# A change to a kernel

A Trainium2 kernel in raw Bass. Each change is traced through the code before it is run; then its result is given, and at the end why.

## The inputs

From the reference program:

~~~python
kernel_name = 'mk_adaln_d2_jaxref_r8_7abfa1'
~~~

The reference program's inputs, by name, type and shape:

~~~text
L0_attn_x: float32 [1, 1024, 256]
L0_attn_Wq: float32 [256, 256]
L0_attn_bq: float32 [256]
L0_attn_Wk: float32 [256, 256]
L0_attn_bk: float32 [256]
L0_attn_Wv: float32 [256, 256]
L0_attn_bv: float32 [256]
L0_attn_Wg: float32 [256, 256]
L0_attn_bg: float32 [256]
L0_attn_Wo: float32 [256, 256]
L0_attn_bo: float32 [256]
L0_ffn_gate_W_packed: int32 [2048, 128]
L0_ffn_gate_scales: float32 [2048, 8]
L0_ffn_up_W_packed: int32 [2048, 128]
L0_ffn_up_scales: float32 [2048, 8]
L0_ffn_down_W_packed: int32 [256, 1024]
L0_ffn_down_scales: float32 [256, 64]
L0_c: float32 [1, 256]
L0_wmod: float32 [256, 1536]
L1_attn_Wq: float32 [256, 256]
L1_attn_bq: float32 [256]
L1_attn_Wk: float32 [256, 256]
L1_attn_bk: float32 [256]
L1_attn_Wv: float32 [256, 256]
L1_attn_bv: float32 [256]
L1_attn_Wo: float32 [256, 256]
L1_attn_bo: float32 [256]
L1_ffn_ln1_w: float32 [256]
L1_ffn_ln2_w: float32 [256]
L1_ffn_Wq: float32 [256, 256]
L1_ffn_Wk: float32 [256, 256]
L1_ffn_Wv: float32 [256, 256]
L1_ffn_Wo: float32 [256, 256]
L1_ffn_A: float32 [256, 16]
L1_ffn_B: float32 [16, 1024]
L1_ffn_W_in_base: float32 [1024, 256]
L1_ffn_W_up_base: float32 [1024, 256]
L1_ffn_W_down: float32 [256, 1024]
L1_c: float32 [1, 256]
L1_wmod: float32 [256, 1536]
~~~

## The kernel

This version passes the check below. Parts that the changes do not touch are left out, as marked.

~~~python
from contextlib import ExitStack
import numpy as np
import concourse.bass as bass
from concourse import mybir
ALU = mybir.AluOpType
ACT = mybir.ActivationFunctionType
AX = mybir.AxisListType.X
F32 = mybir.dt.float32
F32R = mybir.dt.float32r
BF16 = mybir.dt.bfloat16
I32 = mybir.dt.int32
U16 = mybir.dt.uint16
P = 128
T = 1024
D = 256
H = 16
DH = D // H
NT = T // P
KC = D // P
HALF = 512
NH = T // HALF
CHUNK = 64
F0, F1 = 2048, 1024
FC = (F0 // P, F1 // P)
FC_BASE = (0, F0 // P)
R = 16
# ... lines 27 to 40 stand in the diff
def is_diag(c, kt):
    return kt // 4 == c
WT_BANK = (6, 7, 6, 7, 6, 6, 7, 0, 1, 6, 7, 0)
# ... lines 44 to 93 stand in the diff
    ctx = ExitStack()
    with ctx:
        def sb(name, shape, dt=F32):
            return ctx.enter_context(nc.sbuf_tensor(name, shape, dt))
        def sem(name):
            return ctx.enter_context(nc.semaphore(name))
        def overlay(*groups):
            made, most, size = [], 0, {F32: 4, F32R: 4, I32: 4, BF16: 2, U16: 2}
            for group in groups:
                with ExitStack() as e:
                    made.append([e.enter_context(nc.sbuf_tensor(*x)) for x in group])
                most = max(most, sum(int(np.prod(x[1][1:])) * size[x[2]] for x in group))
            sb("hold_" + groups[0][0][0], [P, most // 4], F32)
# ... lines 107 to 121 left out
        (wmod0, raw0), (wmod1,), (parts, vp), (b_hi, m_hi) = overlay(
            [("wmod0", [P, KC, 1536], F32), ("raw0", [P, 5, KC, D], F32)],
            [("wmod1", [P, KC, 1536], F32)],
            [("parts", [P, 2, 3, T], BF16), ("vp", [P, NT, H, 32], F32)],
            [("b_hi", [P, F1], F32R), ("m_hi", [P, T], F32R)])
        raw = sb("raw", [P, 4, KC, D])
        ((packed, wf_hi, wf_lo, wd, nib, sgn, dbl, r16, gl, it, it_hi, it_lo), (_, v1, g, qT, cum, km), (nat,),
         (qr, kr)) = overlay(
            [("packed", [P, 3 * F0], I32), ("wf_hi", [P, 2, 6 * P], F32R), ("wf_lo", [P, 2, 6 * P], F32R),
             ("wd", [P, 2, 6 * P], F32), ("nib", [P, 2, 3 * P], U16), ("sgn", [P, 2, 3 * P], U16),
             ("dbl", [P, 2, 3 * P], BF16), ("r16", [P, 3 * P], U16), ("gl", [P, 2, HALF], F32),
             ("it", [P, 2, HALF], F32), ("it_hi", [P, 2, HALF], F32R), ("it_lo", [P, 2, HALF], F32R)],
# ... lines 134 to 136 left out
            [("qr", [P, H, T], BF16), ("kr", [P, H, T], BF16)])
        (qk,), (pt,), (parts3,) = overlay([("qk", [P, NT, 2 * D], F32)], [("pt", [P, 4, 2, HALF], F32)],
                                          [("parts3", [P, 2, 3, T], BF16)])
        part_sets = [[parts[:, 0], parts[:, 1], other[:, 0], other[:, 1]] for other in (parts2, parts3)]
        t1 = sb("t1", [P, 2, HALF])
        t2 = sb("t2", [P, 2, HALF])
# ... lines 143 to 147 left out
        rope_c = sb("rope_c", [P, 2, NT, DH])
        rope_s = sb("rope_s", [P, 2, NT, DH])
# ... lines 150 to 164 left out
        ident = sb("ident", [P, P])
        identb = sb("identb", [P, P], BF16)
        ones = sb("ones", [P, P])
        bd = sb("bd", [P, VW])
# ... lines 169 to 178 stand in the diff
        a_rep = sb("a_rep", [P, KC, 96])
        a_hi = sb("a_hi", [P, KC, 96], F32R)
        a_lo = sb("a_lo", [P, KC, 96], F32R)
        woa = sb("woa", [P, KC, 96])
        b_raw = sb("b_raw", [P, F1])
        psum = ctx.enter_context(nc.psum_tensor("psum", [P, 8, HALF], F32))
        bank = [psum[:, i, :] for i in range(8)]
        scr = nc.dram_tensor("parts_scratch", [4, P, 3, T], BF16, kind="Internal").ap()
        names = """ld_x ld_vec ld_wmod0 ld_wmod0b ld_raw0 ld_bias ld_rope ld_packed ld_scales ld_wmod1
# ... lines 188 to 195 left out
            qt sp_h sp_r sp_m sp_l pw qr_ld0 qr_ld1 qr_ld2 qr_ld3 vp_e
            p1_s p1_mx m_max m_step m_t m_c m_ld0 m_ld1 s2 ex pv ob ot at_r
# ... lines 198 to 201 left out
        S = {n: sem(n) for n in names}
        block = ctx.enter_context(nc.Block())
        @block.sync
        def _(sp):
            def load(dst, src, s):
                sp.dma_start(dst, src).then_inc(S[s], 16)
# ... lines 208 to 210 left out
            for i, n in enumerate(["L0_c", "L1_c"]):
                load(vrow[2 * i:2 * i + 2, :], a[n].rearrange("o (c p) -> (o c) p", p=P), "ld_vec")
            for i, n in enumerate(["L0_attn_bo", "L1_attn_bv", "L1_attn_bo", "L1_ffn_ln1_w", "L1_ffn_ln2_w"]):
# ... lines 214 to 216 left out
            for i, n in enumerate("qkvgo"):
# ... lines 218 to 238 left out
            for i, n in enumerate("qkvo"):
                load(raw[:, i], a[f"L1_attn_W{n}"].rearrange("(o p) k -> p o k", p=P), "ld_raw1")
            load(a_nat[:, :, :], a["L1_ffn_A"].rearrange("(o p) r -> p o r", p=P), "ld_a")
            sp.wait_ge(S["b_zero"], 1)
            for i in range(3):
                load(b_raw[32 * i:32 * i + R, :], a["L1_ffn_B"], "ld_b")
            sp.wait_ge(S["mod_mm"], 2)
            load(wmod1[:, :, :], a["L1_wmod"].rearrange("(c p) n -> p c n", p=P), "ld_wmod1")
# ... lines 247 to 278 stand in the diff
                         a[f"L1_ffn_{n}"][f * P:(f + 1) * P, :], f"nat{f}")
                load(nat[:, 2 * F0 + f * D:2 * F0 + (f + 1) * D].rearrange("p (o k) -> p o k", o=KC),
                     a["L1_ffn_W_down"][:, f * P:(f + 1) * P].rearrange("(o p) k -> p o k", p=P), f"nat{f}")
            xout = out.rearrange("o (t p) d -> p (o t) d", p=P)
            for v in range(4):
                sp.wait_ge(S["x_upd"], 12 + v + 1)
                sp.dma_start(xout[:, 2 * v:2 * v + 2, :], x[:, 2 * v:2 * v + 2, :]).then_inc(S["out_done"], 16)
            sp.wait_ge(S["out_done"], 64)
        @block.tensor
        def _(pe):
            def mm3(dst, st_hi, st_lo, mv_hi, mv_lo, first, last):
                pe.matmul(dst, st_hi, mv_hi, start=first, stop=False)
                pe.matmul(dst, st_hi, mv_lo, start=False, stop=False)
                return pe.matmul(dst, st_lo, mv_hi, start=False, stop=last)
# ... lines 293 to 301 left out
            def layer_norm(n):
                for u in range(4):
                    half, dt = divmod(u, 2)
# ... lines 305 to 311 left out
            def token_major(t, dst, c0, c1):
                for kc in range(KC):
                    m = mm3(dst, h_hi[:, kc, t * P:(t + 1) * P], h_lo[:, kc, t * P:(t + 1) * P],
                            w_hi[:, kc, c0:c1], w_lo[:, kc, c0:c1], kc == 0, kc == KC - 1)
                return m
            def attention_transposes(k):
                for u in range(4):
                    half, dt = divmod(u, 2)
# ... lines 320 to 324 left out
            def out_projection(k):
                for u in range(4):
                    half, dt = divmod(u, 2)
# ... lines 328 to 526 left out
            for w in range(8):
                dt, is_k, half = w // 4, (w // 2) % 2, w % 2
# ... lines 529 to 531 left out
                for j in range(4):
                    c0 = is_k * D + dt * P
                    m = pe.transpose(bank[w % 4][:, j * P:(j + 1) * P], qk[:, 4 * half + j, c0:c0 + P], ident[:, :])
                m.then_inc(S["qt"], 1)
            def attention(l):
                pe.wait_ge(S["sp_r"], 8 * l + 8)
                pe.wait_ge(S["vp_e"], 8 * l + 8)
                pe.wait_ge(S["kr_ones"], 1)
                pe.wait_ge(S["const_ok"], 1)
                def bank_free(before):
                    if before is None:
# ... lines 543 to 600 stand in the diff
                                          start=kt == 0, stop=kt == 4 * c + 3)
                        m.then_inc(S["pv"], 2)
                    elif what == "out":
                        n = 8 * l + i
                        pe.wait_ge(S["ob"], n + 1)
                        bank_free(at[1])
# ... lines 607 to 613 stand in the diff
            for i in range(2):
                pe.wait_ge(S["at_e"], 4 + i + 1)
                weight(9 + i, raw[:, i])
            out_projection(1)
# ... lines 618 to 642 left out
            for w in range(8):
                dt, is_k, half = w // 4, (w // 2) % 2, w % 2
# ... lines 645 to 647 left out
                tok = slice(half * HALF, (half + 1) * HALF)
                for kc in range(KC):
                    c0 = is_k * D + dt * P
                    m = mm3(bank[w % 4][:, :], w_hi[:, kc, c0:c0 + P], w_lo[:, kc, c0:c0 + P],
                            h_hi[:, kc, tok], h_lo[:, kc, tok], kc == 0, kc == KC - 1)
                m.then_inc(S["qt"], 1)
# ... lines 654 to 681 left out
        def _(act):
# ... lines 683 to 689 left out
            def layer_norm_mod(n):
                l, second = divmod(n, 2)
                act.wait_ge(S["mod_ok"], (1, 2, 3, 3)[n])
                for u in range(4):
                    half, dt = divmod(u, 2)
                    act.wait_ge(S["ln_t"], 4 * n + u + 1)
                    act.activation(hT[:, dt, half * HALF:(half + 1) * HALF], bank[u][:, :], ACT.Identity,
                                   scale=onep[:, l, 6 * second + 2 + dt:6 * second + 3 + dt],
                                   bias=mod[:, l, 6 * second + dt:6 * second + dt + 1]).then_inc(S["ln_f"], 1)
            def attention_out(k):
                for u in range(4):
                    half, dt = divmod(u, 2)
                    act.wait_ge(S["att_t"], 4 * k + u + 1)
                    b, dst = bank[(6, 7, 0, 1)[u]], attT[k][:, dt, half * HALF:(half + 1) * HALF]
                    if k == 1:
                        q = act.activation(dst, b[:, :], ACT.Identity, bias=vec[:, 3, dt:dt + 1])
                    else:
                        q = act.copy(dst, b[:, :])
                    q.then_inc(S["at_e"], 1)
            def projected(k):
                act.wait_ge(S["mod_ok"], k + 2)
                for u in range(4):
                    half, dt = divmod(u, 2)
                    act.wait_ge(S["wo_m"], 4 * k + u + 1)
                    act.activation(y[:, dt, half * HALF:(half + 1) * HALF], bank[2 + u][:, :], ACT.Identity,
                                   scale=gate[:, k, 4 + dt:5 + dt], bias=gbo[:, k, dt:dt + 1]).then_inc(S["ysem"], 1)
            def v_copy(l):
                for t in range(NT):
# ... lines 718 to 720 left out
                    act.copy(vp[:, t, :, 0:DH], bank[5 + 2 * (t % 2)][:, 0:D].rearrange("p (h d) -> p h d", h=H)
                             ).then_inc(S["vp_e"], 1)
            def split(l):
                def middle(w):
                    act.wait_ge(S["sp_r"], 8 * l + w + 1)
                    n, half = divmod(w, 2)
                    act.copy(part_sets[l][n][:, (1, 2)[n % 2], half * HALF:(half + 1) * HALF], rest[:, w % 2, :]
                             ).then_inc(S["sp_m"], 1)
                for w in range(9):
                    if w < 8:
                        n, half = divmod(w, 2)
                        act.wait_ge(S["qt"], 8 * l + w + 1)
                        if l == 1:
                            act.wait_ge(S["pw"], 16 * (n + 1))
                        act.copy(part_sets[l][n][:, (0, 1)[n % 2], half * HALF:(half + 1) * HALF], bank[w % 4][:, :]
# ... lines 736 to 738 left out
            def mlp_operand_hi(u):
                half, dt = divmod(u, 2)
                act.wait_ge(S["h_f"], u + 1)
                act.copy(h_hi[:, dt, half * HALF:(half + 1) * HALF], t2[:, u % 2, :]).then_inc(S["h_hi_s"], 1)
# ... lines 743 to 751 stand in the diff
                        b = 4 + 2 * at[0]
                        act.activation(pt[:, n % 4, :, 0:w], psum[:, b:b + 2, 0:w], ACT.Exp, scale=0.25
                                       ).then_inc(S["ex"], 1)
# ... lines 755 to 770 stand in the diff
            def mlp_weights_hi(f, i):
                n = FC_BASE[f] + i
                if n >= 2:
                    act.wait_ge(S["fdn"], 2 * (n - 1))
                for k, (b, c0, c1) in enumerate([(6, 0, 512), (7, 512, 768)]):
                    act.wait_ge(S["wf_t"], 2 * n + k + 1)
                    act.copy(wf_hi[:, i % 2, c0:c1], bank[b][:, 0:c1 - c0]).then_inc(S["wf_h"], 1)
            def mlp(f, func):
                units = 2 * FC[f]
                for n in range(units + 1):
                    N = 2 * FC_BASE[f] + n
                    if n < units:
# ... lines 783 to 789 left out
                        act.copy(it_hi[:, N % 2, :], it[:, N % 2, :]).then_inc(S["it_h"], 1)
# ... lines 791 to 793 left out
            act.copy(vec[:, :, :], bank[4][:, 0:7 * KC].rearrange("p (i c) -> p i c", c=KC)).then_inc(S["vec_ok"], 1)
# ... lines 795 to 806 left out
            for t in range(NT):
                act.wait_ge(S["q_t"], t + 1)
                act.copy(qT[:, :, t * P:(t + 1) * P], bank[t % 2][:, 0:D].rearrange("p (c k) -> p c k", c=KC)
# ... lines 810 to 820 left out
            for u in range(4):
                half, dt = divmod(u, 2)
# ... lines 823 to 836 left out
            act.copy(woa[:, :, :], bank[1][:, 0:192].rearrange("p (c k) -> p c k", c=KC)).then_inc(S["woa_ok"], 1)
# ... lines 838 to 847 left out
            for half in range(2):
                act.wait_ge(S["rb_m"], half + 1)
                act.copy(rb[:, half * HALF:(half + 1) * HALF], bank[4 + half][:, :]).then_inc(S["rb_ok"], 1)
            for u in range(4):
                half, dt = divmod(u, 2)
                act.wait_ge(S["a_f"], u + 1)
                act.copy(h_hi[:, dt, half * HALF:(half + 1) * HALF], t2[:, u % 2, :]).then_inc(S["a_hi_s"], 1)
# ... lines 855 to 869 left out
        def _(ve_):
            dve = ve_
            def weight_lo(i, n, off):
                dve.wait_ge(S["wt_hi"], i + 1)
                dve.tensor_tensor(w_lo[:, :, off:off + D], bank[WT_BANK[i]][:, :].rearrange("p (c k) -> p c k", c=KC),
                                  w_hi[:, :, off:off + D].bitcast(F32), ALU.subtract).then_inc(S["wt_lo"], 1)
# ... lines 876 to 885 left out
            def layer_norm(n):
# ... lines 887 to 891 left out
                for t in range(NT):
                    dve.tensor_scalar(xn[:, t, :], x[:, t, :], mv[:, t, 0:1], rs[:, t:t + 1],
                                      ALU.subtract, ALU.mult).then_inc(S["ln_xn"], 1)
            def halves(n):
                for u in range(5):
# ... lines 897 to 901 left out
                    if u >= 1:
# ... lines 903 to 905 left out
                        dve.tensor_tensor(h_lo[:, dt, tok], hT[:, dt, tok], h_hi[:, dt, tok].bitcast(F32),
                                          ALU.subtract).then_inc(S["ln_hl"], 1)
# ... lines 908 to 914 left out
            def modulation_rest(l):
# ... lines 916 to 919 left out
                dve.tensor_scalar(gtmp[:, 1, l, :], mod[:, l, :], -1.0, None, ALU.mult).then_inc(S["mod_1"], 1)
# ... lines 921 to 958 left out
            def split(l):
                for w in range(9):
                    if w < 8:
                        n, half = divmod(w, 2)
# ... lines 963 to 965 left out
                        dve.tensor_tensor(rest[:, w % 2, :], bank[w % 4][:, :],
                                          part_sets[l][n][:, (0, 1)[n % 2], half * HALF:(half + 1) * HALF], ALU.subtract
                                          ).then_inc(S["sp_r"], 1)
                    if w >= 1:
                        n, half = divmod(w - 1, 2)
                        tok = slice(half * HALF, (half + 1) * HALF)
                        dve.wait_ge(S["sp_m"], 8 * l + w)
                        dve.tensor_tensor(part_sets[l][n][:, (2, 0)[n % 2], tok], rest[:, (w - 1) % 2, :],
                                          part_sets[l][n][:, (1, 2)[n % 2], tok], ALU.subtract).then_inc(S["sp_l"], 1)
            def scaled_product(u, w, f_sem, ok_sem, ok_base):
                half, dt = divmod(u, 2)
                tok = slice(half * HALF, (half + 1) * HALF)
# ... lines 978 to 980 left out
                dve.scalar_tensor_tensor(t2[:, u % 2, :], hT[:, dt, tok], vec[:, w, dt:dt + 1], rb[:, tok],
                                         ALU.mult, ALU.mult).then_inc(S[f_sem], 1)
            def scaled_low(u, hi_sem, ok_sem):
                half, dt = divmod(u, 2)
                tok = slice(half * HALF, (half + 1) * HALF)
                dve.wait_ge(S[hi_sem], u + 1)
                dve.tensor_tensor(h_lo[:, dt, tok], t2[:, u % 2, :], h_hi[:, dt, tok].bitcast(F32),
                                  ALU.subtract).then_inc(S[ok_sem], 1)
            def low_rank_halves():
# ... lines 990 to 992 left out
                dve.tensor_tensor(a_lo[:, :, :], a_rep[:, :, :], a_hi[:, :, :].bitcast(F32), ALU.subtract
                                  ).then_inc(S["ab"], 1)
                dve.wait_ge(S["ld_b"], 48)
                dve.wait_ge(S["pw"], 16 * 8)
                dve.tensor_copy(b_hi[0:96, :], b_raw[0:96, :]).then_inc(S["bst"], 1)
                dve.wait_ge(S["bst"], 1)
                dve.tensor_tensor(b_hi[32:64, :], b_raw[32:64, :], b_hi[32:64, :].bitcast(F32), ALU.subtract
                                  ).then_inc(S["bst"], 1)
            def mlp_operands(k):
# ... lines 1002 to 1004 left out
                elif k <= 8 and k % 2 == 1:
                    scaled_product(k // 2, 6, "h_f", "h_ok", 0)
                elif k <= 8:
                    scaled_low(k // 2 - 1, "h_hi_s", "h_ok")
# ... lines 1009 to 1030 stand in the diff
                            dve.wait_ge(S["att_w"], 8 + n)
                        b = bank[at[0]][:, :].rearrange("p (t h d) -> p t h d", t=4, h=4)
                        dve.reciprocal(rd[:, :, :], b[:, :, :, DH]).then_inc(S["at_r"], 1)
                        dve.wait_ge(S["at_r"], n + 1)
                        dve.tensor_tensor(att[:, 4 * c:4 * c + 4, 4 * gp * DH:4 * (gp + 1) * DH].rearrange(
                            "p t (h d) -> p t h d", h=4), b[:, :, :, 0:DH],
                            rd[:, :, :].unsqueeze(3).to_broadcast([P, 4, 4, DH]), ALU.mult).then_inc(S["att_w"], 1)
            def dequantise_bits(i):
# ... lines 1039 to 1047 left out
                for k, s in enumerate((6, 2)):
                    dve.tensor_scalar(nib[:, k, :], r16[:, :], s, 0x1C0, ALU.logical_shift_left, ALU.bitwise_and)
                for k, s in enumerate((12, 8)):
# ... lines 1051 to 1053 left out
            def dequantise_value(i):
# ... lines 1055 to 1057 left out
                dve.tensor_scalar(dbl[:, :, :], nib[:, :, :].bitcast(BF16), 2.0, -0.25, ALU.mult, ALU.add
# ... lines 1059 to 1065 left out
            def mlp_weights_lo(f, i):
# ... lines 1067 to 1069 left out
                for k, (b, c0, c1) in enumerate([(6, 0, 512), (7, 512, 768)]):
                    dve.wait_ge(S["wf_h"], 2 * n + k + 1)
                    dve.tensor_tensor(wf_lo[:, i % 2, c0:c1], bank[b][:, 0:c1 - c0],
                                      wf_hi[:, i % 2, c0:c1].bitcast(F32), ALU.subtract).then_inc(S["wf_l"], 1)
            def mlp(f):
                units = 2 * FC[f]
                for n in range(units):
# ... lines 1077 to 1079 left out
                    if N >= 2:
                        dve.wait_ge(S["it_l"], N - 1)
                    dve.tensor_tensor(it[:, N % 2, :], bank[5][:, :], gl[:, N % 2, :], ALU.mult).then_inc(S["it_s"], 1)
                    if n % 2 == 0 and n // 2 + 1 < FC[f]:
# ... lines 1084 to 1090 stand in the diff
            layer_norm(0)
            modulation_first()
            for i in range(4):
# ... lines 1094 to 1129 left out
            def normalise(t):
                dve.wait_ge(S["cr"], t + 1)
                b = bank[4 + t % 2][:, 0:2 * VW].rearrange("p (f e) -> p f e", f=2)
                dve.tensor_tensor(att[:, t, :].rearrange("p (f h d) -> p f h d", f=2, h=8),
                                  b[:, :, 0:P].rearrange("p f (h d) -> p f h d", h=8),
                                  rc[:, 1, :, :].unsqueeze(3).to_broadcast([P, 2, 8, DH]), ALU.mult
# ... lines 1136 to 1138 left out
            for c in range(16):
# ... lines 1140 to 1144 left out
                dst = cum[:, 0, :, :] if c == 0 else km[:, c % 2, :, :]
# ... lines 1146 to 1164 left out
            dve.tensor_scalar(scales[:, :, :, :], scales[:, :, :, :], 4.0, None, ALU.mult).then_inc(S["s4"], 1)
# ... lines 1166 to 1200 left out
            dve.tensor_scalar(ve[:, :], ss[:, :], 1.0 / D, 1e-6, ALU.mult, ALU.add).then_inc(S["ss_ve"], 1)
# ... lines 1202 to 1215 left out
            for half in range(2):
                dve.wait_ge(S["ha_m"], half + 1)
                dve.wait_ge(S["z_ok"], half + 1)
                dve.scalar_tensor_tensor(t2[0:96, half, :], t1[0:96, half, :], 0.1, bank[half][0:96, :],
                                         ALU.mult, ALU.mult).then_inc(S["mm_f"], 1)
# ... lines 1221 to 1234 left out
        def _(pool):
# ... lines 1236 to 1238 left out
            pool.memset(tri[:, :], 0.0).then_inc(S["idz"], 1)
# ... lines 1240 to 1243 left out
            pool.tensor_scalar(identb[:, :], ident[:, :], 1.0, None, ALU.mult).then_inc(S["ident_ok"], 1)
            blocks = bd[:, 0:P].rearrange("p (h d) -> p h d", d=DH)
            pool.affine_select(out=blocks, in_=blocks, compare_op=ALU.is_ge, fill=0.0, base=0,
                               pattern=[[-DH, 8], [0, DH]], channel_multiplier=1).then_inc(S["idz"], 1)
            pool.affine_select(out=bd[:, P:VW], in_=bd[:, P:VW], compare_op=ALU.is_ge, fill=0.0, base=0,
                               pattern=[[-DH, 8]], channel_multiplier=1).then_inc(S["idz"], 1)
# ... lines 1250 to 1254 left out
            pool.affine_select(out=bd[:, P:VW], in_=bd[:, P:VW], compare_op=ALU.is_ge, fill=0.0, base=DH - 1,
                               pattern=[[DH, 8]], channel_multiplier=-1).then_inc(S["const_ok"], 1)
            pool.memset(b_raw[0:96, :], 0.0).then_inc(S["b_zero"], 1)
            pool.memset(a_rep[:, :, :], 0.0).then_inc(S["a_rep_ok"], 1)
            def rope_sin(l, t):
# ... lines 1260 to 1262 left out
                for i in range(2):
                    if l == 0:
                        v = [z.rearrange("p (h j two) -> p h two j", h=2 * H, two=2) for z in (t2[:, t % 2, :], qk[:, t, :])]
                        s = rope_s[:, l, t, :].rearrange("p (j two) -> p two j", two=2)[:, i, :]
                    else:
                        v = [z.rearrange("p (h two j) -> p h two j", h=2 * H, two=2) for z in (t2[:, t % 2, :], qk[:, t, :])]
                        s = rope_s[:, l, t, :].rearrange("p (two j) -> p two j", two=2)[:, i, :]
                    q = pool.tensor_tensor(v[0][:, :, i, :], v[1][:, :, 1 - i, :],
                                           s.unsqueeze(1).to_broadcast([P, 2 * H, DH // 2]), ALU.mult)
# ... lines 1272 to 1277 left out
            for i in range(3):
                q = pool.tensor_scalar(a_rep[:, :, 32 * i:32 * i + R], a_nat[:, :, :], 1.0, None, ALU.mult)
            q.then_inc(S["a_rep_ok"], 1)
            pool.wait_ge(S["sg"], 1)
            for t in range(NT):
                pool.wait_ge(S["ca"], t + 1)
                pool.tensor_tensor(att[:, t, :], att[:, t, :], g[:, t, :], ALU.mult).then_inc(S["att_w"], 1)
            def mlp(f):
                def scale(i):
# ... lines 1287 to 1289 left out
                    for m in range(3):
                        src = nib[:, :, m * P:(m + 1) * P].bitcast(BF16).rearrange("p n (b j) -> p b j n", b=8)
                        q = pool.tensor_tensor(
                            wd[:, i % 2, m * D:(m + 1) * D].rearrange("p (b j n) -> p b j n", b=8, n=2), src,
                            scales[:, m, i, :].unsqueeze(2).unsqueeze(3).to_broadcast([P, 8, 16, 2]), ALU.mult)
# ... lines 1295 to 1301 left out
                for n in range(2 * FC[f]):
# ... lines 1303 to 1306 left out
                    pool.tensor_tensor(it_lo[:, N % 2, :], it[:, N % 2, :], it_hi[:, N % 2, :].bitcast(F32),
                                       ALU.subtract).then_inc(S["it_l"], 1)
# ... lines 1309 to 1312 left out
            for t in range(NT):
                rope_sin(1, t)
            pool.wait_ge(S["rp_t2"], 16)
            pool.memset(kr[PARTS_ROWS:PARTS_ROWS + 3, :, :].bitcast(F32),
# ... lines 1317 to 1338 stand in the diff
def rope_tables():
    f = np.float32
    cos, sin = np.zeros((2, T, DH), f), np.zeros((2, T, DH), f)
    inv = (f(1.0) / np.power(f(10000.0), np.arange(0, DH, 2, dtype=f) / f(DH))).astype(f)
# ... lines 1343 to 1345 left out
    theta = np.power(f(10000.0), f(-2.0) * np.arange(DH // 2, dtype=f) / f(DH)).astype(f)
# ... lines 1347 to 1372 left out
~~~

## The check

Each version is built for the chip and then run in the instruction-level simulator with its race detector on. The run must end, and the outputs must be finite and agree with the reference within bounds. A version can fail by a data race, a semaphore race, a deadlock, NaN or inf, wrong values, a read of memory that it has not written, or a refusal by the build. The simulator fills memory that was never written with NaN and refuses most reads of bytes that still belong to an earlier tile.

## Change 1, to the kernel above

~~~diff
--- before.py
+++ after.py
@@ -27,14 +27,24 @@
 VW = P + 8
 PARTS_ROWS = 96
 NEG = -1.0e30
-P1 = [(qt, ch) for qt in range(NT) for ch in range(qt // 4 + 1)]
-P2 = [(c, kt) for c in range(NH) for kt in range(4 * c + 4)]
+BLOCKS = [(0, 0), (0, 1), (1, 0), (1, 1), (2, 0), (2, 1), (3, 1), (3, 0)]
 GROUPS = H // 4
-P1_AHEAD = 56
-SPARE = GROUPS * len(P2) - 12
-ROWMAX_LAG = 6
-def p1_width(qt, ch):
-    return min(HALF, (qt + 1) * P - ch * HALF)
+def p1_banks():
+    banks = []
+    for blk, (g, c) in enumerate(BLOCKS):
+        for ch in range(c + 1):
+            for qt in range(4 * c, 4 * c + 4):
+                w = min(HALF, (qt + 1) * P - ch * HALF)
+                k = HALF // w
+                for h0 in range(0, 4, k):
+                    banks.append((blk, g, c, qt, ch, w, h0, k))
+    return banks
+BANKS = p1_banks()
+BANKS_END = [max(i for i, x in enumerate(BANKS) if x[0] == blk) + 1 for blk in range(len(BLOCKS))]
+STEPS = [(blk, g, c, kt) for blk, (g, c) in enumerate(BLOCKS) for kt in range(4 * c + 4)]
+STEPS_END = [max(i for i, x in enumerate(STEPS) if x[0] == blk) + 1 for blk in range(len(BLOCKS))]
+FULL = [blk for blk, (g, c) in enumerate(BLOCKS) if c == 1]
+SPARE = len(STEPS) - 12
 def p2_cols(c, kt):
     q0 = max(kt * P, c * HALF)
     return q0, (c + 1) * HALF - q0
@@ -44,50 +54,104 @@
 KV_BANK = (2, 3, 6)
 RING = 3
 def attention_order():
-    order, done, used = [], 0, 0
-    holder = [None] * RING
-    total = H * len(P1)
-    def in_ring(what, i):
-        nonlocal used
+    hop = 200.0
+    order, used = [], 0
+    holder, freed = [None] * RING, [0.0] * RING
+    pe = dve = act = 0.0
+    banks = scores = values = 0
+    maxima, outs = [], []
+    loaded = [None] * len(BLOCKS)
+    ex = {}
+    pair_free = [0.0, 0.0]
+    value_end = []
+    copied = 0.0
+    def in_ring(what, i, cost):
+        nonlocal used, pe
         b = used % RING
+        pe = max(pe, freed[b]) + cost
         order.append((what, i, b, holder[b]))
         holder[b] = (what, i)
         used += 1
-    def chunks(n):
-        nonlocal done
-        for _ in range(n):
-            if done < total:
-                in_ring("max", done)
-                done += 1
-                if done % len(P1) == ROWMAX_LAG and done > len(P1):
-                    in_ring("rowmax", done // len(P1) - 1)
-                if done == total:
-                    in_ring("rowmax", H - 1)
-    chunks(P1_AHEAD)
-    steps = GROUPS * len(P2)
-    pending = []
-    for i in range(steps + 1):
-        if i < steps:
-            order.append(("score", i, 0))
-        chunks(1)
-        if i < steps:
-            order.append(("score", i, 1))
-        chunks(1)
-        chunks(1)
-        if i >= 1:
-            order.append(("value", i - 1))
-        chunks(1)
-        for b in pending:
-            in_ring("out", b)
-        pending = []
-        if i >= 1:
-            g, s = divmod(i - 1, len(P2))
-            c, kt = P2[s]
-            if kt == 4 * c + 3:
-                order.append(("copy", 2 * g + c))
-                pending = [2 * g + c]
-    for b in pending:
-        in_ring("out", b)
+        return b
+    def ready_score():
+        if scores == 2 * len(STEPS):
+            return None
+        i, half = divmod(scores, 2)
+        blk = STEPS[i][0]
+        if loaded[blk] is None:
+            return None
+        t = max(pair_free[half], loaded[blk])
+        if i >= 2:
+            if values < i - 1:
+                return None
+            t = max(t, value_end[i - 2])
+        return t
+    def ready_value():
+        if values == len(STEPS) or (values, 1) not in ex:
+            return None
+        blk, _, c, kt = STEPS[values]
+        return max(ex[(values, 1)] + hop, copied if kt == 0 else 0.0)
+    while values < len(STEPS) or maxima or outs:
+        choice = []
+        ring = freed[used % RING]
+        if maxima:
+            choice.append((max(maxima[0][0], ring), 0, "rowmax"))
+        if outs:
+            choice.append((max(outs[0][0], ring), 1, "out"))
+        if banks < len(BANKS):
+            choice.append((ring, 2, "max"))
+        t = ready_value()
+        if t is not None:
+            choice.append((t, 3, "value"))
+        t = ready_score()
+        if t is not None:
+            choice.append((t, 4, "score"))
+        now = [x for x in choice if x[0] <= pe]
+        t, _, what = min(now, key=lambda x: x[1]) if now else min(choice)
+        pe = max(pe, t)
+        if what == "max":
+            blk, g, c, qt, ch, w, h0, k = BANKS[banks]
+            b = in_ring("max", banks, k * (w / 2.4 + 14 + 58 * (ch == qt // 4)))
+            dve = max(dve, pe + hop) + 157 + 1.04 * k * w
+            freed[b] = dve + hop
+            banks += 1
+            if banks == BANKS_END[blk]:
+                if c == 1:
+                    dve += 250
+                maxima.append((dve + 1700, blk))
+        elif what == "rowmax":
+            blk = maxima.pop(0)[1]
+            b = in_ring("rowmax", blk, 80)
+            act = max(act, pe + hop) + 255
+            freed[b] = act + hop
+            loaded[blk] = act + 3300
+        elif what == "out":
+            blk = outs.pop(0)[1]
+            b = in_ring("out", blk, 520)
+            dve = max(dve, pe + hop) + 700
+            freed[b] = dve + hop
+        elif what == "score":
+            i, half = divmod(scores, 2)
+            blk, g, c, kt = STEPS[i]
+            w = p2_cols(c, kt)[1]
+            pe += 2 * (w / 2.4 + 14 + 58 * is_diag(c, kt))
+            order.append(("score", i, half))
+            act = max(act, pe + hop) + 160 + 1.7 * w
+            ex[(i, half)] = act
+            pair_free[half] = act + hop
+            scores += 1
+        else:
+            blk, g, c, kt = STEPS[values]
+            w = p2_cols(c, kt)[1]
+            pe += 4 * w / 2.4 + 130
+            order.append(("value", values))
+            value_end.append(pe)
+            values += 1
+            if values == STEPS_END[blk]:
+                order.append(("copy", blk))
+                act = max(act, pe + hop) + 590
+                copied = act + hop
+                outs.append((copied, blk))
     return order
 ORDER = attention_order()
 def build(nc, a, out):
@@ -169,10 +233,10 @@
         minus1 = sb("minus1", [P, 1])
         tri = sb("tri", [P, P], BF16)
         rc = sb("rc", [P, 2, 2, 8])
-        mx = sb("mx", [P, 2, NT, 2])
-        m8 = sb("m8", [P, 2, NT])
-        mr = sb("mr", [P, NT])
-        m3 = sb("m3", [P, 2, 3, NT], BF16)
+        mx = sb("mx", [P, 2, 4, 4, 2])
+        m16 = sb("m16", [P, 2, 4, 4])
+        mr = sb("mr", [P, 16])
+        m3 = sb("m3", [P, 2, 3, 16], BF16)
         m3T = sb("m3T", [P, 2, P], BF16)
         rd = sb("rd", [P, 4, 4])
         a_nat = sb("a_nat", [P, KC, R])
@@ -247,32 +311,40 @@
             sp.wait_ge(S["wt_t"], 9)
             for i, n in enumerate("qkvo"):
                 load(raw[:, i], a[f"L1_ffn_W{n}"].rearrange("(o p) k -> p o k", p=P), "ld_raw2")
-            def spread(l, dt):
+            def parts_out(l, dt):
                 for is_k in range(2):
                     w2 = 2 * dt + is_k
                     sp.wait_ge(S["sp_l"], 2 * (4 * l + w2 + 1))
                     sp.dma_start(scr[w2], part_sets[l][w2][:, :, :]).then_inc(S["pw"], 16)
-                for four in range(2):
-                    for is_k, (dst, order) in enumerate([(qr, (0, 1, 0, 1, 0, 2)), (kr, (1, 1, 2, 2, 0, 1))]):
-                        w2 = 2 * dt + is_k
-                        if four == 0:
-                            sp.wait_ge(S["pw"], 16 * (4 * l + 2 * dt + 2))
-                        for slot, part in enumerate(order):
-                            sp.dma_start(dst[DH * slot:DH * (slot + 1), 8 * dt + 4 * four:8 * dt + 4 * four + 4, :],
-                                         scr[w2, 4 * DH * four:4 * DH * (four + 1), part, :].rearrange(
-                                             "(h d) t -> d h t", d=DH)).then_inc(S[f"qr_ld{2 * dt + four}"], 16)
-            def row_max(l, h):
-                n = H * l + h
+            def spread(l, gp):
+                dt, four = divmod(gp, 2)
+                if four == 0:
+                    sp.wait_ge(S["pw"], 16 * (4 * l + 2 * dt + 2))
+                for is_k, (dst, order) in enumerate([(qr, (0, 1, 0, 1, 0, 2)), (kr, (1, 1, 2, 2, 0, 1))]):
+                    for slot, part in enumerate(order):
+                        sp.dma_start(dst[DH * slot:DH * (slot + 1), 4 * gp:4 * gp + 4, :],
+                                     scr[2 * dt + is_k, 4 * DH * four:4 * DH * (four + 1), part, :].rearrange(
+                                         "(h d) t -> d h t", d=DH)).then_inc(S[f"qr_ld{gp}"], 16)
+            def row_max(l, blk):
+                n = len(BLOCKS) * l + blk
+                g, c = BLOCKS[blk]
                 sp.wait_ge(S["m_c"], n + 1)
-                sp.dma_start(qr[PARTS_ROWS:PARTS_ROWS + 3, h, :], m3T[0:3 * NT, h % 2, :]
-                             ).then_inc(S[f"m_ld{h % 2}"], 16)
+                for part in range(3):
+                    sp.dma_start(qr[PARTS_ROWS + part, 4 * g:4 * g + 4, c * HALF:(c + 1) * HALF],
+                                 m3T[16 * part:16 * part + 16, n % 2, :]).then_inc(S[f"m_ld{n % 2}"], 16)
             for l in range(2):
-                for dt in range(2):
-                    spread(l, dt)
-                for h in range(H):
-                    row_max(l, h)
-            sp.wait_ge(S["s2"], 2 * 2 * GROUPS * len(P2))
-            sp.wait_ge(S["p1_s"], 2 * H * len(P1))
+                parts_out(l, 0)
+                spread(l, 0)
+                spread(l, 1)
+                parts_out(l, 1)
+                row_max(l, 0)
+                spread(l, 2)
+                row_max(l, 1)
+                spread(l, 3)
+                for blk in range(2, len(BLOCKS)):
+                    row_max(l, blk)
+            sp.wait_ge(S["s2"], 2 * 2 * len(STEPS))
+            sp.wait_ge(S["p1_s"], 2 * len(BANKS))
             for f in range(FC[1]):
                 for m, n in enumerate(["W_in_base", "W_up_base"]):
                     load(nat[:, m * F0 + f * D:m * F0 + (f + 1) * D],
@@ -543,58 +615,59 @@
                         return
                     what, i = before
                     if what == "max":
-                        pe.wait_ge(S["p1_mx"], H * len(P1) * l + i + 1)
+                        pe.wait_ge(S["p1_mx"], len(BANKS) * l + i + 1)
                     elif what == "rowmax":
-                        pe.wait_ge(S["m_c"], H * l + i + 1)
+                        pe.wait_ge(S["m_c"], len(BLOCKS) * l + i + 1)
                     else:
                         pe.wait_ge(S["att_w"], 8 * (l + 1) + i + 1)
+                groups = []
                 for what, i, *at in ORDER:
                     if what == "max":
-                        n = H * len(P1) * l + i
-                        h, (qt, ch) = i // len(P1), P1[i % len(P1)]
-                        w = p1_width(qt, ch)
+                        blk, g, c, qt, ch, w, h0, k = BANKS[i]
+                        if g not in groups:
+                            groups.append(g)
+                            pe.wait_ge(S[f"qr_ld{g}"], 16 * 12 * (l + 1))
+                        bank_free(at[1])
                         diag = ch == qt // 4
-                        if i % (4 * len(P1)) == 0:
-                            pe.wait_ge(S[f"qr_ld{h // 4}"], 16 * 12 * (l + 1))
-                        bank_free(at[1])
-                        b = bank[at[0]]
-                        m = pe.matmul(b[:, 0:w], qr[0:PARTS_ROWS, h, qt * P:(qt + 1) * P],
-                                      kr[0:PARTS_ROWS, h, ch * HALF:ch * HALF + w], start=True, stop=not diag)
-                        if diag:
-                            m = pe.matmul(b[:, w - P:w], identb[:, :], tri[:, :], start=False, stop=True)
+                        for j in range(k):
+                            h = 4 * g + h0 + j
+                            b = bank[at[0]][:, j * w:(j + 1) * w]
+                            m = pe.matmul(b, qr[0:PARTS_ROWS, h, qt * P:(qt + 1) * P],
+                                          kr[0:PARTS_ROWS, h, ch * HALF:ch * HALF + w], start=True, stop=not diag)
+                            if diag:
+                                m = pe.matmul(b[:, w - P:w], identb[:, :], tri[:, :], start=False, stop=True)
                         m.then_inc(S["p1_s"], 1)
                     elif what == "rowmax":
-                        n = H * l + i
+                        n = len(BLOCKS) * l + i
                         pe.wait_ge(S["m_step"], 4 * n + 4)
                         bank_free(at[1])
-                        pe.transpose(bank[at[0]][:, :].bitcast(BF16)[0:3 * NT, 0:P],
-                                     m3[:, i % 2, :, :].rearrange("p a b -> p (a b)"), identb[:, :]
+                        pe.transpose(bank[at[0]][:, :].bitcast(BF16)[0:48, 0:P],
+                                     m3[:, n % 2, :, :].rearrange("p a b -> p (a b)"), identb[:, :]
                                      ).then_inc(S["m_t"], 1)
                     elif what == "score":
-                        gp, s = divmod(i, len(P2))
-                        n = 2 * (GROUPS * len(P2) * l + i) + at[0]
-                        q0, w = p2_cols(*P2[s])
-                        kt = P2[s][1]
+                        blk, gp, c, kt = STEPS[i]
+                        n = 2 * (len(STEPS) * l + i) + at[0]
+                        q0, w = p2_cols(c, kt)
+                        if kt == 0 and at[0] == 0:
+                            nb = len(BLOCKS) * l + blk
+                            pe.wait_ge(S[f"m_ld{nb % 2}"], 48 * (nb // 2 + 1))
+                        if i >= 1:
+                            pe.wait_ge(S["ex"], n - 1)
                         for j in range(2):
                             h = 4 * gp + 2 * at[0] + j
-                            if s == 0:
-                                pe.wait_ge(S[f"m_ld{h % 2}"], 16 * (8 * l + h // 2 + 1))
-                            if j == 0 and 2 * i + at[0] >= 2:
-                                pe.wait_ge(S["ex"], n - 1)
                             m = pe.matmul(bank[4 + 2 * at[0] + j][:, 0:w], kr[0:PARTS_ROWS + 3, h, kt * P:(kt + 1) * P],
-                                          qr[0:PARTS_ROWS + 3, h, q0:q0 + w], start=True, stop=not is_diag(*P2[s]))
-                            if is_diag(*P2[s]):
+                                          qr[0:PARTS_ROWS + 3, h, q0:q0 + w], start=True, stop=not is_diag(c, kt))
+                            if is_diag(c, kt):
                                 m = pe.matmul(bank[4 + 2 * at[0] + j][:, 0:P], tri[:, :], identb[:, :],
                                               start=False, stop=True)
                         m.then_inc(S["s2"], 1)
                     elif what == "value":
-                        gp, s = divmod(i, len(P2))
-                        n = 2 * (GROUPS * len(P2) * l + i)
-                        c, kt = P2[s]
+                        blk, gp, c, kt = STEPS[i]
+                        n = 2 * (len(STEPS) * l + i)
                         q0, w = p2_cols(c, kt)
                         pe.wait_ge(S["ex"], n + 2)
-                        if kt == 0 and 8 * l + 2 * gp + c:
-                            pe.wait_ge(S["ob"], 8 * l + 2 * gp + c)
+                        if kt == 0 and 8 * l + blk:
+                            pe.wait_ge(S["ob"], 8 * l + blk)
                         for j in range(4):
                             m = pe.matmul(bank[3][32 * j:32 * j + 32, q0 - c * HALF:q0 - c * HALF + w],
                                           vp[:, kt, 4 * gp + j, :], pt[:, (n + j // 2) % 4, j % 2, 0:w],
@@ -607,7 +680,7 @@
                         for j in range(4):
                             m = pe.transpose(bank[at[0]][:, j * P:(j + 1) * P], osb[:, n % 2, j * P:(j + 1) * P], ident[:, :])
                         m.then_inc(S["ot"], 1)
-                pe.wait_ge(S["p1_mx"], H * len(P1) * (l + 1))
+                pe.wait_ge(S["p1_mx"], len(BANKS) * (l + 1))
             attention(0)
             attention_transposes(1)
             pe.wait_ge(S["ld_raw2"], 64)
@@ -743,9 +816,9 @@
             def attention(l):
                 for what, i, *at in ORDER:
                     if what == "score":
-                        gp, s = divmod(i, len(P2))
-                        n = 2 * (GROUPS * len(P2) * l + i) + at[0]
-                        w = p2_cols(*P2[s])[1]
+                        blk, gp, c, kt = STEPS[i]
+                        n = 2 * (len(STEPS) * l + i) + at[0]
+                        w = p2_cols(c, kt)[1]
                         act.wait_ge(S["s2"], n + 1)
                         if n >= 4:
                             act.wait_ge(S["pv"], n - 3)
@@ -755,16 +828,15 @@
                         if l == 1 and at[0] == 1 and i - SPARE in (1, 3, 5, 7):
                             mlp_operand_hi((i - SPARE) // 2)
                     elif what == "rowmax":
-                        n = H * l + i
+                        n = len(BLOCKS) * l + i
                         act.wait_ge(S["m_t"], n + 1)
                         if n >= 2:
-                            act.wait_ge(S[f"m_ld{i % 2}"], 16 * (n // 2))
-                        act.copy(m3T[0:3 * NT, i % 2, :], bank[at[0]][:, :].bitcast(BF16)[0:3 * NT, 0:P]
+                            act.wait_ge(S[f"m_ld{n % 2}"], 48 * (n // 2))
+                        act.copy(m3T[0:48, n % 2, :], bank[at[0]][:, :].bitcast(BF16)[0:48, 0:P]
                                  ).then_inc(S["m_c"], 1)
                     elif what == "copy":
                         n = 8 * l + i
-                        gp, c = divmod(i, 2)
-                        act.wait_ge(S["pv"], 2 * (GROUPS * len(P2) * l + gp * len(P2) + (4 if c == 0 else 12)))
+                        act.wait_ge(S["pv"], 2 * (len(STEPS) * l + STEPS_END[i]))
                         if n >= 2:
                             act.wait_ge(S["ot"], n - 1)
                         act.copy(osb[:, n % 2, :], bank[3][:, :]).then_inc(S["ob"], 1)
@@ -1009,22 +1081,23 @@
             def attention(l):
                 for what, i, *at in ORDER:
                     if what == "max":
-                        n = H * len(P1) * l + i
-                        h, (qt, ch) = i // len(P1), P1[i % len(P1)]
+                        n = len(BANKS) * l + i
+                        blk, g, c, qt, ch, w, h0, k = BANKS[i]
+                        nb = len(BLOCKS) * l + blk
                         dve.wait_ge(S["p1_s"], n + 1)
-                        if i % len(P1) == 0 and H * l + h >= 2:
-                            dve.wait_ge(S["m_max"], H * l + h - 1)
-                        dve.tensor_reduce(mx[:, h % 2, qt, ch:ch + 1], bank[at[0]][:, 0:p1_width(qt, ch)], AX, ALU.max
+                        if i == (BANKS_END[blk - 1] if blk else 0) and nb >= 2:
+                            dve.wait_ge(S["m_step"], 4 * (nb - 1))
+                        dst = mx[:, nb % 2, h0:h0 + k, qt - 4, ch] if c else m16[:, nb % 2, h0:h0 + k, qt]
+                        dve.tensor_reduce(dst, bank[at[0]][:, 0:k * w].rearrange("p (k w) -> p k w", k=k), AX, ALU.max
                                           ).then_inc(S["p1_mx"], 1)
-                        if i % len(P1) == len(P1) - 1:
+                        if c and i == BANKS_END[blk] - 1:
                             dve.wait_ge(S["p1_mx"], n + 1)
-                            if H * l + h >= 2:
-                                dve.wait_ge(S["m_step"], 4 * (H * l + h - 1))
-                            dve.tensor_reduce(m8[:, h % 2, :], mx[:, h % 2, :, :], AX, ALU.max).then_inc(S["m_max"], 1)
+                            dve.tensor_reduce(m16[:, nb % 2, :, :], mx[:, nb % 2, :, :, :], AX, ALU.max
+                                              ).then_inc(S["m_max"], 1)
                     elif what == "score" and l == 1 and at[0] == 0 and i >= SPARE:
                         mlp_operands(i - SPARE)
                     elif what == "out":
-                        gp, c = divmod(i, 2)
+                        gp, c = BLOCKS[i]
                         n = 8 * l + i
                         dve.wait_ge(S["ot"], n + 1)
                         if n:
@@ -1084,7 +1157,6 @@
                         mlp_weights_lo(f, n // 2 + 1)
                     if f == 0 and n // 2 + 2 < FC[f]:
                         (dequantise_bits, dequantise_value)[n % 2](n // 2 + 2)
-            dve.memset(mx[:, :, :, :], -3.0e38)
             dve.memset(ones[:, :], 1.0)
             for t0 in range(0, NT, 2):
                 layer_norm_stats(0, t0)
@@ -1317,22 +1389,24 @@
                         float(np.array([0xBF80BF80], np.uint32).view(np.float32)[0])).then_inc(S["kr_ones"], 1)
             pool.wait_ge(S["kr_ones"], 1)
             def attention(l):
-                for what, i, *at in ORDER:
-                    if what == "max" and i % len(P1) == len(P1) - 1:
-                        h = i // len(P1)
-                        n = H * l + h
-                        b = h % 2
-                        pool.wait_ge(S["m_max"], n + 1)
-                        if n >= 2:
-                            pool.wait_ge(S["m_t"], n - 1)
-                        pool.tensor_scalar(m3[:, b, 0, :], m8[:, b, :], 1.0, None, ALU.mult).then_inc(S["m_step"], 1)
-                        pool.wait_ge(S["m_step"], 4 * n + 1)
-                        pool.tensor_tensor(mr[:, :], m8[:, b, :], m3[:, b, 0, :], ALU.subtract).then_inc(S["m_step"], 1)
-                        pool.wait_ge(S["m_step"], 4 * n + 2)
-                        pool.tensor_scalar(m3[:, b, 1, :], mr[:, :], 1.0, None, ALU.mult).then_inc(S["m_step"], 1)
-                        pool.wait_ge(S["m_step"], 4 * n + 3)
-                        pool.tensor_tensor(m3[:, b, 2, :], mr[:, :], m3[:, b, 1, :], ALU.subtract
-                                           ).then_inc(S["m_step"], 1)
+                for blk, (g, c) in enumerate(BLOCKS):
+                    n = len(BLOCKS) * l + blk
+                    b = n % 2
+                    if c:
+                        pool.wait_ge(S["m_max"], len(FULL) * l + FULL.index(blk) + 1)
+                    else:
+                        pool.wait_ge(S["p1_mx"], len(BANKS) * l + BANKS_END[blk])
+                    if n >= 2:
+                        pool.wait_ge(S["m_t"], n - 1)
+                    m = m16[:, b, :, :].rearrange("p h q -> p (h q)")
+                    pool.tensor_scalar(m3[:, b, 0, :], m, 1.0, None, ALU.mult).then_inc(S["m_step"], 1)
+                    pool.wait_ge(S["m_step"], 4 * n + 1)
+                    pool.tensor_tensor(mr[:, :], m, m3[:, b, 0, :], ALU.subtract).then_inc(S["m_step"], 1)
+                    pool.wait_ge(S["m_step"], 4 * n + 2)
+                    pool.tensor_scalar(m3[:, b, 1, :], mr[:, :], 1.0, None, ALU.mult).then_inc(S["m_step"], 1)
+                    pool.wait_ge(S["m_step"], 4 * n + 3)
+                    pool.tensor_tensor(m3[:, b, 2, :], mr[:, :], m3[:, b, 1, :], ALU.subtract
+                                       ).then_inc(S["m_step"], 1)
             attention(0)
             attention(1)
             mlp(1)
~~~

### Trace

1. Hunks in order.
- Constants: `P1`/`P2` give way to `BLOCKS`, `BANKS`, `STEPS`; `SPARE` is `len(STEPS) - 12`.
- `attention_order` becomes a timed list scheduler over ring banks 0-2.
- `mx`, `m16`, `mr`, `m3` are resized.
- SP: `parts_out`, per-group `spread`, per-block `row_max` with three DMAs on `m_ld0/1`.
- PE: max banks with k heads, 48-row transpose, new score/value indexing.
- ACT: `m3T[0:48]`, waits in 48s, copy by `STEPS_END`.
- DVE: reduce into `mx` or `m16`; the `mx` memset goes.
- Pool: loop over blocks, waiting on `m_max` or `p1_mx`.

2. Counts. For c=0, qt 0..3 gives w = 128, 256, 384, 512 and k = 4, 2, 1, 1, so 1+2+4+4 = 11 banks. For c=1, ch 0 gives w=512, 16 banks, and ch 1 gives 11, so 27. Ends are 11, 38, 49, 76, 87, 114, 141, 152. `STEPS` has 4·4+4·8 = 48, as before, so `SPARE` stays 36. `k*w` is at most 512 fp32, one bank.

3. Does the scheduler end? `scores` needs `loaded[blk]`, set by "rowmax", which follows all of a block's banks. A pending block sits in `maxima`, so `choice` is not empty. `ready_score` returns None until `values >= i-1`, so `value_end[i-2]` exists. The loop runs until 48 values, and no `maxima` or `outs`, remain.

4. Can start=True of a second head in a bank spoil the first? For w=128, j=0 writes columns 0:128 and adds `tri` there before j=1 starts. The later start clears bits, not data, as the Trainium skill's PSUM page states, and nothing accumulates on head 0 again. Matmuls finish in program order, so the inc on the last `m` covers all four.

5. Does every `mx` cell get written without the memset? A c=1 block writes `mx[:, nb%2, h0:h0+k, qt-4, ch]` for both ch, all qt 4..7 and all four heads: 32 cells, all covered. c=0 writes `m16` for qt 0..3, 16 cells. The final `tensor_reduce` maps [P,4,4,2] to [P,4,4] after `dve.wait_ge(S["p1_mx"], n + 1)`.

6. Reuse of `m16` and `mx`. At the first bank of nb, DVE waits `m_step >= 4*(nb-1)`, which is all four Pool steps of block nb-2. For nb=2 that is 4; for nb=8 (layer 1) it is 28, block 6. Pool read `m16` in steps 1 and 2 of that block, so the write is ordered. A same-parity `mx` was reduced by DVE before Pool's `m_max` wait.

7. Pool sources. For blocks 1, 3, 5, 6, `FULL.index` gives 0..3 and `m_max` counts 1..4, then 5..8. For c=0 blocks, `p1_mx >= BANKS_END`, e.g. 11, 49, 87, 152. Only the bank reduces increment `p1_mx`, in DVE order. `m3[b]` is rewritten after `m_t >= n-1`, transpose n-2. `mr` is rewritten after `4*n+1`, past the last read of n-1.

8. Row layout. The transpose puts part a, head h, query tile q at partition 16a+4h+q. `m3T[16*part:16*part+16]` is [16,128], and the destination `qr[96+part, 4g:4g+4, c*512:(c+1)*512]` is 4×512. Both run h, q, p, 2048 elements. The old DMA also paired unlike shapes, [3,1024] with [24,128]. Does an integer partition index lose the partition? The indexing form for a first row, `tile[0, :]`, is normal; the exact pattern built for SBUF here is not visible in the printed code. This stays the residual risk.

9. `m_ld`. Three DMAs give 48 per block; PE waits `48*(nb//2+1)`: nb=0 48, nb=2 96, nb=15 384. Could block n+2's increments fill block n's count? ACT waits `48*(n//2)` before overwriting `m3T`, so n+2's DMAs cannot issue until n's are all landed. The DMA page's warning about shared semaphores is met.

10. SP deadlock? SP issues `row_max(l,0)` before `spread(l,2)`, so PE must pass rowmax 0 before the first group-2 bank, index 76. Rowmax 0 becomes ready 1700 ns after bank 10, and a bank costs DVE about 290 to 690 ns, so within several banks; it has priority 0. Likewise rowmax 1, ready about 1950 ns after bank 37, precedes group 3 at bank 114. `parts_out(l,1)` waits only `sp_l` from DVE's `split`, before attention.

11. Second cycle: DVE at block nb needs Pool nb-2, which needs transpose nb-4. At least 38 banks lie between the end of block nb-4 and the start of nb for each block from 4 up (blocks nb-3..nb-1), far over 1700 ns. No cycle.

12. Scores: `ex >= n-1` frees the pair used by n-2. `pt` slot n%4 needs `pv >= n-3`; the scheduler puts value i-2 before score i. Value at kt=0 waits `ob >= 8l+blk`, and that copy is earlier in `ORDER`. Copy waits `2*(48*l+STEPS_END[i])`; for i=0 that is 8, the end of four steps at two each. Out of block i uses `BLOCKS[i]` for `att`, and `bank_free` counts `8*(l+1)+i+1`, matching DVE order.

13. The block order ends with (3,1) then (3,0). Does a later `att` reader rely on the old order? The waits in `attention_transposes` are left out; they cannot be judged. At the end `att_w` reaches the same total.

14. Overwrites. `nat` shares bytes with `qr`; SP waits `s2 >= 192` and `p1_s >= 304`, exactly 4·48 and 2·152. Row loads touch rows 96..98 and max matmuls read 0:96; score (0,0) reads tokens 0:512 while block 1 loads 512:1024. No overlap.

15. Space: `mx` +128, `m16` +64, `mr` +32, `m3` +96 bytes a partition; small. New reduces and Pool ops have SBUF operands, or PSUM on DVE, and are legal.

16. MLP operands at steps 36..47: ACT's `mlp_operand_hi` at (k-1, half 1) precedes DVE's `scaled_low` at score k in `ORDER`, as before.

17. Weighing: no fault follows from the printed lines. The riskiest new access is the three-DMA row load into `qr`, ordered by `pe.wait_ge(S[f"m_ld{nb % 2}"], 48 * (nb // 2 + 1))` with ACT's matching wait. What is left is the integer-indexed destination and the unseen transposes' waits. The forecast is a pass.

Verdict before the run: it passes the check (chance of passing: 79 in 100).

### Result

The version was refused by the build.

~~~text
ValueError: I-133: neuron-cc cannot compile the DMA traced at kernel.py:333. Its destination access pattern on qr is [[1024, 4], [128, 4], [1, 128]] ([step, count] in elements, after Bass reshaped it to match the other side), starting at element 1572864. Dim 0 has a step of 1024, but dim 0 on SB visits partitions, which are 16384 elements apart in this tensor. To stay inside one partition, make that partition dim 0 with a count of 1 and put the steps in later dims, for example tile[p : p + 1, :].rearrange("o (a b) -> o a b", b=...). To visit several partitions, step a multiple of 16384 elements, or issue one DMA for each step of dim 0.
  line 1445, in kernel: r = _run(nc, [arrays], core_ids=[0])
~~~

## Trying a fix

Step 8's residual risk is the fault: `qr[PARTS_ROWS + part, ...]` starts at 1572864 = 96 * 16384 (part 0), and dim 0 became the head step [1024, 4]. Four per-head DMAs over `PARTS_ROWS:PARTS_ROWS + 3` restore a partition dim 0 and the old three-dim form; `m3` must be head-major.

~~~diff
--- before.py
+++ after.py
@@ -236,6 +236,6 @@
         mx = sb("mx", [P, 2, 4, 4, 2])
         m16 = sb("m16", [P, 2, 4, 4])
-        mr = sb("mr", [P, 16])
-        m3 = sb("m3", [P, 2, 3, 16], BF16)
+        mr = sb("mr", [P, 4, 4])
+        m3 = sb("m3", [P, 2, 4, 3, 4], BF16)
         m3T = sb("m3T", [P, 2, P], BF16)
         rd = sb("rd", [P, 4, 4])
@@ -330,7 +330,7 @@
                 g, c = BLOCKS[blk]
                 sp.wait_ge(S["m_c"], n + 1)
-                for part in range(3):
-                    sp.dma_start(qr[PARTS_ROWS + part, 4 * g:4 * g + 4, c * HALF:(c + 1) * HALF],
-                                 m3T[16 * part:16 * part + 16, n % 2, :]).then_inc(S[f"m_ld{n % 2}"], 16)
+                for j in range(4):
+                    sp.dma_start(qr[PARTS_ROWS:PARTS_ROWS + 3, 4 * g + j, c * HALF:(c + 1) * HALF],
+                                 m3T[12 * j:12 * j + 12, n % 2, :]).then_inc(S[f"m_ld{n % 2}"], 16)
             for l in range(2):
                 parts_out(l, 0)
@@ -643,5 +643,5 @@
                         bank_free(at[1])
                         pe.transpose(bank[at[0]][:, :].bitcast(BF16)[0:48, 0:P],
-                                     m3[:, n % 2, :, :].rearrange("p a b -> p (a b)"), identb[:, :]
+                                     m3[:, n % 2, :, :, :].rearrange("p h a q -> p (h a q)"), identb[:, :]
                                      ).then_inc(S["m_t"], 1)
                     elif what == "score":
@@ -651,5 +651,5 @@
                         if kt == 0 and at[0] == 0:
                             nb = len(BLOCKS) * l + blk
-                            pe.wait_ge(S[f"m_ld{nb % 2}"], 48 * (nb // 2 + 1))
+                            pe.wait_ge(S[f"m_ld{nb % 2}"], 64 * (nb // 2 + 1))
                         if i >= 1:
                             pe.wait_ge(S["ex"], n - 1)
@@ -832,5 +832,5 @@
                         act.wait_ge(S["m_t"], n + 1)
                         if n >= 2:
-                            act.wait_ge(S[f"m_ld{n % 2}"], 48 * (n // 2))
+                            act.wait_ge(S[f"m_ld{n % 2}"], 64 * (n // 2))
                         act.copy(m3T[0:48, n % 2, :], bank[at[0]][:, :].bitcast(BF16)[0:48, 0:P]
                                  ).then_inc(S["m_c"], 1)
@@ -1399,12 +1399,12 @@
                     if n >= 2:
                         pool.wait_ge(S["m_t"], n - 1)
-                    m = m16[:, b, :, :].rearrange("p h q -> p (h q)")
-                    pool.tensor_scalar(m3[:, b, 0, :], m, 1.0, None, ALU.mult).then_inc(S["m_step"], 1)
+                    m = m16[:, b, :, :]
+                    pool.tensor_scalar(m3[:, b, :, 0, :], m, 1.0, None, ALU.mult).then_inc(S["m_step"], 1)
                     pool.wait_ge(S["m_step"], 4 * n + 1)
-                    pool.tensor_tensor(mr[:, :], m, m3[:, b, 0, :], ALU.subtract).then_inc(S["m_step"], 1)
+                    pool.tensor_tensor(mr[:, :, :], m, m3[:, b, :, 0, :], ALU.subtract).then_inc(S["m_step"], 1)
                     pool.wait_ge(S["m_step"], 4 * n + 2)
-                    pool.tensor_scalar(m3[:, b, 1, :], mr[:, :], 1.0, None, ALU.mult).then_inc(S["m_step"], 1)
+                    pool.tensor_scalar(m3[:, b, :, 1, :], mr[:, :, :], 1.0, None, ALU.mult).then_inc(S["m_step"], 1)
                     pool.wait_ge(S["m_step"], 4 * n + 3)
-                    pool.tensor_tensor(m3[:, b, 2, :], mr[:, :], m3[:, b, 1, :], ALU.subtract
+                    pool.tensor_tensor(m3[:, b, :, 2, :], mr[:, :, :], m3[:, b, :, 1, :], ALU.subtract
                                        ).then_inc(S["m_step"], 1)
             attention(0)
~~~

Each destination is now three partitions by 512 tokens, fed by twelve rows of 128, the old transfer's form. Transposed row 12h + 4·part + q meets head, part and query tile in order. Four increments of 16 match the waits of 64 on PE and ACT, ending at 512. Tile sizes stay unchanged. Remaining risks are a fault this refusal hid, such as the new block order meeting unseen waits, or a race in the row loads. Chance of passing: 77 in 100.

The patched version failed with a data race.

~~~text
RaceCondition: Single-core race (core 0)
WRITE(pt) without proper synchronization with prior op READ(parts3) that updates pw to 112, but this WRITE only waited on pw >= 96. The prior op is SDMA packets on HWDGE queue of SP (qSPDynamicHW) engines 0,1,2,3,4,5,6,7,8,9,10,11,12,13,14,15 (#153 on engine 0).
Prior Instruction I-227 :  SP DMACopy wait:S[sp_l]>=14 out=[dt.bfloat16@parts_scratch_set+786432:[[3072, 128], [1, 3072]]] in=[dt.bfloat16@parts3_set:[[6144, 128], [1, 3072]]] queue=qSPDynamicHW mode=Copy oob_is_err=True cce_op=AluOpType.bypass single_packet=False ant_dge_precooked=True  update:S[pw]+=16
Current Instruction I-5899 : ACT Activation wait:S[pv]>=93 out=[dt.float32@pt_set:[[4096, 128], [1, 1024]]] in=[dt.float32@psum_set+2048:[[4096, 128], [1, 1024]], 0, 0.25, 0] func=ActivationFunctionType.Exp  update:S[ex]++1
~~~

### A second try, on top of the first

The run shows the refusal gone and a fault it had hidden. `pt` and `parts3` are overlaid. I-227 is the layer 1 scratch store of `part_sets[1][2]`, which reads `parts3` and brings `pw` to 16 * 7 = 112. ACT's layer 1 `Exp` writes `pt` knowing only `pw` 96, likely through SP's wait of 16 * (4 + 2) in `spread(1, 0)`. Formerly `spread(1, 1)` waited for 128 before any `row_max`, and `m_ld0` gated the scores. The change puts `row_max(l, 0)` between `parts_out(l, 1)` and `spread(l, 2)`, where that wait now stands, so scores and `Exp` may start while either `parts3` store still reads. ACT needs all eight counts, 128, before its first layer 1 `pt` write. Waiting on ACT covers both stores and leaves SP's early row loads in place.

~~~diff
--- before.py
+++ after.py
@@ -815,4 +815,6 @@
                 act.copy(h_hi[:, dt, half * HALF:(half + 1) * HALF], t2[:, u % 2, :]).then_inc(S["h_hi_s"], 1)
             def attention(l):
+                if l == 1:
+                    act.wait_ge(S["pw"], 16 * 8)
                 for what, i, *at in ORDER:
                     if what == "score":
~~~

The wait counts every `pw` increment, 64 from each layer, so both reads of `parts3` end before `pt` is overwritten and no later increment can confuse it. It cannot deadlock by the printed lines: SP issues both stores before it needs any layer 1 `m_c`, and they depend only on `split(1)`, which precedes attention. The remaining risk is another ordering lost with the early row loads, or a reader of `att` late in the kernel. Chance of passing: 77 in 100.

The patched version passed the check.

The run bears out the second cause, and the patch cures the race: layer 1's first `pt` write now follows every store. It also holds ACT's first layer 1 `rowmax` copy, which needs no such order. SP's `row_max(1, 0)` waits for that copy through `m_c`, so in layer 1 it stays ahead of `spread(1, 2)` in program order but no longer loads before all the stores have finished; "leaves SP's early row loads in place" is true of the order only. A wait just before the first layer 1 `Exp` would order the race alone. "they depend only on `split(1)`" is false: SP also reaches them only after layer 0's `row_max` calls and, for the second pair, the `pw` wait of `spread(1, 0)`. ACT's own `m_ld` waits end at 448. The patched version was not run on a chip.

## Why change 1 failed

The rule of the first fault comes from the build's message: dim 0 on SB visits partitions, so its step must be whole rows of the tensor unless its count is 1. The Trainium skill's DMA page says likewise that the DGE takes the partition from dim 0 only. Before the change the row load sliced three rows in dim 0 and took one head.

The second fault falls under another rule: a compute engine may overwrite bytes shared by two tensors only once every DMA that reads them is known to have finished reading, here through its full semaphore count. Before the change SP's own `pw` wait in the second `spread` of a layer stood ahead of every row load, so the wait of the scores on `m_ld0` carried that knowledge to ACT. Interleaving row loads with the group spreads broke this chain, and a direct wait on ACT supplies it again.

On a chip. The build refuses this version, so no program exists and nothing reaches a chip.

The trace in hindsight. Step 8 went wrong. It matched element counts and order, asked "Does an integer partition index lose the partition?", and let it go because `tile[0, :]` is "normal" and the pattern "is not visible". It was derivable: `qr` is [P, 16, 1024], so the index leaves [[1024, 4], [1, 512]], with 1024 in the partition place. The replaced line's slice `qr[PARTS_ROWS:PARTS_ROWS + 3, h, :]` was the contrast. Step 17's "no fault follows from the printed lines" is false for the same reason.

Step 14 covered only `nat` in the overlay and did not ask about `pt` over `parts3`, the pair that raced once the build accepted the kernel. Step 10 noted that SP issues `row_max(l,0)` before `spread(l,2)`, but asked only whether that could deadlock, not which `pw` wait the scores had lost.

Step 10's "about 290 to 690 ns" is wrong at the low end: `k * w` is 384 or 512 in every bank, so the scheduler's cost is about 556 or 689 ns; its conclusion does not change.

To carry over. When a DMA's SBUF side is re-sliced, write out its [step, count] list after indexing and check that dim 0 steps whole rows or has a count of 1. An integer partition index followed by a multi-element slice moves a free-dim step into the partition place. When a change moves a DMA ahead of a wait, list which overlaid tensors were protected by that wait through the DMA's own semaphore.
